# A change to a kernel

A Trainium2 kernel in Tile. Each change is traced through the code before it is run; then its result is given, and at the end why.

## The inputs

From the reference program:

~~~python
kernel_name = 'mk_decoder_preln_d1_seqx_r4_af1ab0'
~~~

The reference program's inputs, by name, type and shape:

~~~text
x: float32 [2, 512, 1024]
ctx_4096: float32 [2, 1024, 1024]
L0_attn_w_qkv: float32 [1536, 1024]
L0_attn_b_qkv: float32 [1536]
L0_attn_w_o: float32 [1024, 1024]
L0_attn_b_o: float32 [1024]
L0_xattn_x1_scale: float32 [1]
L0_xattn_x1_zp: float32 [1]
L0_xattn_x2_scale: float32 [1]
L0_xattn_x2_zp: float32 [1]
L0_ffn_W_org: float32 [1024, 1024]
L0_ffn_lora_down: float32 [8, 1024, 64]
L0_ffn_lora_up: float32 [8, 64, 1024]
L0_ffn_lora_keys: float32 [8, 128]
L0_ffn_Wq: float32 [128, 1024]
~~~

## The kernel

This version passes the check below.

~~~python
import math
from contextlib import ExitStack
import concourse.bass as bass
import concourse.tile as tile
from concourse import mybir
from concourse.masks import make_identity
from concourse._compat import with_exitstack
F32 = mybir.dt.float32
BF16 = mybir.dt.bfloat16
AF = mybir.ActivationFunctionType
ALU = mybir.AluOpType
AX = mybir.AxisListType
P = 128
B, S, D = 2, 512, 1024
NH, NKV, HD = 32, 8, 32
CTX = 1024
E, R = 8, 64
KD = 128
NT = S // P
NK = D // P
NC = NH * HD // P
KV = NKV * HD
EPS = 1e-5
QMIN, QMAX = 0.0, 255.0
ROUND = 1.5 * 2.0**23
MASKED = -1e20
BIG = 3.0e38
HALF = 128.0
IN_ORDER = {
    getattr(mybir.EngineType, n) for n in ('PE', 'DVE', 'Activation', 'Pool')
}
NS = 3
QUERIES = ((3,), (2,), (1, 0))
KEYS = ((0,), (1,), (2, 3))
SLOT_S = (3.4, 2.9, 3.8)
SLOT_T = (0.8, 1.6, 0.8)
SIDE = (3.4, 3.8, 3.2)
FILL_1 = 123.0
FILL_2 = 90.0
@with_exitstack
def kernel_body(
    ctx: ExitStack,
    tc: tile.TileContext,
    x: bass.AP,
    cx: bass.AP,
    wqT: bass.AP,
    wkvT: bass.AP,
    bqk: bass.AP,
    bv: bass.AP,
    woT: bass.AP,
    bo: bass.AP,
    qp: bass.AP,
    worgT: bass.AP,
    down: bass.AP,
    up: bass.AP,
    keysT: bass.AP,
    wqfT: bass.AP,
    cos: bass.AP,
    sin: bass.AP,
    out: bass.AP,
):
    nc = tc.nc
    ctx.enter_context(tc.manual_schedule(engines=IN_ORDER))
    stack = ctx.enter_context(ExitStack())
    pool = lambda name, bufs, on=stack, **kw: on.enter_context(tc.tile_pool(name=name, bufs=bufs, **kw))
    PSUM = bass.MemoryType.PSUM
    const = pool("const", 1)
    ring = pool("ring", 1)
    act = pool("act", 3)
    xres = pool("xres", 1)
    xnp = pool("xn", 2)
    small = pool("small", 2)
    ps_mm = pool("ps_mm", 3, space=PSUM)
    attn = ExitStack()
    kvp = pool("kv", 2, attn)
    qtp = pool("qt", 8, attn)
    rope = pool("rope", 1, attn)
    ptp = pool("pt", 1, attn)
    msp = pool("ms", 3, attn)
    rows = pool("rows", 2, attn)
    ps_sc = pool("ps_sc", 1, attn, space=PSUM)
    ps_pv = pool("ps_pv", 1, attn, space=PSUM)
    def constant(shape, name, dtype=F32):
        return const.tile(shape, dtype, tag=name, name=name)
    def load_x(dst, i):
        nc.sync.dma_start(dst, x[i * P : (i + 1) * P, :])
    xt = [xres.tile([P, D], F32, tag=f"x{t}", name=f"x0_{t}") for t in range(NT)]
    load_x(xt[0], 0)
    ident = constant([P, P], "ident")
    make_identity(nc, ident)
    identb = constant([P, P], "identb", BF16)
    nc.vector.tensor_copy(identb, ident)
    ones = constant([P, P], "ones")
    nc.gpsimd.memset(ones, 1.0)
    onesb = constant([P, P], "onesb", BF16)
    nc.gpsimd.memset(onesb, 1.0)
    power = constant([P, 1], "power")
    nc.gpsimd.memset(power, -0.5)
    mask = constant([P, S], "mask", BF16)
    nc.gpsimd.memset(mask, 0.0)
    nc.gpsimd.affine_select(
        out=mask[:, S - P :],
        in_=mask[:, S - P :],
        compare_op=ALU.is_ge,
        fill=MASKED,
        base=0,
        pattern=[[-1, P]],
        channel_multiplier=1,
    )
    spread = constant([P, P], "spread", BF16)
    nc.gpsimd.memset(spread, 1.0)
    for sign, base in ((1, -3), (-1, 5)):
        nc.gpsimd.affine_select(
            out=spread,
            in_=spread,
            compare_op=ALU.is_ge,
            fill=0.0,
            base=base,
            pattern=[[-32 * sign, 4], [0, 32]],
            channel_multiplier=sign,
        )
    terms = []
    for i in range(2):
        m = constant([P, NT, 4, 32], f"terms{i}", BF16)
        nc.gpsimd.memset(m, 0.0)
        terms.append(m)
    def load_tiles(src, name, cols, per, width, where):
        rows = src.shape[0]
        tiles = []
        for j in range(rows // P // per):
            w = where([P, per, width], f"{name}{j}")
            nc.sync.dma_start(
                w, src[j * per * P : (j + 1) * per * P, cols].rearrange("(c p) n -> p c n", p=P)
            )
            tiles.append(w)
        return lambda k: tiles[k // per][:, k % per, :]
    def load_rows(src, name, where):
        n = src.shape[1]
        return load_tiles(src, name, slice(0, n), 1024 // n, n, where)
    def ring_a(shape, name, dtype=F32):
        return ring.tile(shape, dtype, tag="a", bufs=4, name=name)
    def ring_b(shape, name, dtype=F32):
        return ring.tile(shape, dtype, tag="b", bufs=8, name=name)
    mm_pools = [ps_mm] * 3
    mm_count = [0]
    def mm(shape, name, dtype=F32):
        mm_count[0] += 1
        return mm_pools[mm_count[0] % len(mm_pools)].tile(shape, dtype, tag="mm", name=name)
    turn = [0]
    xn_done = []
    def evacuate(dst, src):
        turn[0] += 1
        if turn[0] % 2 or not xn_done or free[0]:
            nc.scalar.copy(dst, src)
        else:
            nc.vector.tensor_copy(dst, src)
    def moments(src, name):
        st = small.tile([P, 2, 6], F32, tag="bnst", name=f"st_{name}")
        for h in range(2):
            nc.vector.bn_stats(st[:, h, :], src[:, h * 512 : (h + 1) * 512])
        mv = small.tile([P, 2], F32, tag="mv", name=f"mv_{name}")
        nc.vector.bn_aggr(mv, st.rearrange("p a b -> p (a b)"))
        rstd = small.tile([P, 1], F32, tag="rstd", name=f"rstd_{name}")
        nc.vector.tensor_scalar(rstd, mv[:, 1:2], EPS, None, ALU.add)
        nc.gpsimd.tensor_tensor(rstd, rstd, power, ALU.pow)
        return mv[:, 0:1], rstd
    def normal(dst, src, mean, rstd):
        nc.vector.tensor_scalar(dst, src, mean, rstd, ALU.subtract, ALU.mult)
    def transpose_f32(dst, t, src, name):
        for g in range(NK // 4):
            ps = mm([P, 4, P], f"tr_{name}_{g}")
            for j in range(4):
                k = 4 * g + j
                nc.tensor.transpose(ps[:, j, :], src[:, k * P : (k + 1) * P], ident)
                yield 0.11
            evacuate(dst[:, 4 * g : 4 * g + 4, t * P : (t + 1) * P], ps)
    now = [0.0]
    done = {}
    def finish(key):
        done[key] = now[0]
    def ready(key, us):
        return key in done and now[0] >= done[key] + us
    queue = []
    credit = [0.0]
    at = [0.0]
    def step():
        key, gen = queue[0]
        try:
            us = next(gen)
            if us is None:
                return False
            credit[0] -= us
            now[0] += us
        except StopIteration:
            queue.pop(0)
            if key[0] != "q" and key[0] != "k":
                finish(key)
        return True
    def may_start():
        key = queue[0][0]
        if key == "post":
            return at[0] >= NC + 1.5
        return key[0] != "q" or key[1] <= at[0] + NC - 2.25
    def fill(us):
        credit[0] += us
        while queue and credit[0] > 0 and may_start():
            if not step():
                credit[0] = min(credit[0], 3.0)
                break
    def need(key):
        while key not in done:
            if any(k == key for k, _ in queue):
                step()
            else:
                side_piece()
    soon, side = [], []
    spare = [0.0]
    free = [False]
    def piece(us, fn, key=None, where=side, apart=False):
        where.append((us, fn, key, apart))
        if free[0]:
            side_piece()
    def side_piece():
        us, fn, key, _ = (soon or side).pop(0)
        fn()
        spare[0] -= us
        if key:
            finish(key)
    def side_work(us):
        spare[0] = min(spare[0], 1.0) + us
        begun = False
        while soon or (side and not (begun and side[0][3])):
            if spare[0] <= 0:
                break
            begun = begun or not soon
            side_piece()
    def force(key):
        while key not in done:
            side_piece()
    swap = [i ^ 1 for i in range(32)]
    xT, kTs, vs, qTs, wo = {}, {}, {}, {}, []
    def rotate(dst, ps, bias_col, key):
        name = "_".join(map(str, key))
        bias = bqk_sb[:, bias_col : bias_col + 1]
        bias_swapped = bsw_sb[:, bias_col : bias_col + 1]
        def first():
            sh = rope.tile([P, S], F32, tag="sh", name=f"sh_{name}")
            nc.vector.stream_shuffle(sh, ps, swap)
            nc.vector.scalar_tensor_tensor(sh, sh, bias_swapped, sin_sb, ALU.add, ALU.mult)
            def second():
                nc.vector.scalar_tensor_tensor(dst, ps, bias, cos_sb, ALU.add, ALU.mult)
                nc.vector.tensor_tensor(dst, dst, sh, ALU.add)
            soon.insert(0, (1.5, second, key, False))
        piece(1.5, first, None, soon)
    def g_project(dst, b, w, bias_col, key):
        ps = mm([P, S], "pj_" + "_".join(map(str, key)))
        for k in range(NK):
            nc.tensor.matmul(ps, w(k), xT[b][:, k, :], start=(k == 0), stop=(k == NK - 1))
            yield 0.86
        rotate(dst, ps, bias_col, key)
    def g_k(b, c):
        if b not in kTs:
            kTs[b] = kvp.tile([P, 2, S], F32, tag="kT", name=f"kT{b}")
        yield from g_project(kTs[b][:, c, :], b, wk[c], NC + c, ("k", b, c))
    def g_q(b, c):
        qTs[b, c] = qtp.tile([P, S], F32, tag="qT", name=f"qT{b}_{c}")
        yield from g_project(qTs[b, c], b, wq[c], c, ("q", b * NC + c))
        if b == B - 1:
            wo_k = ring_b([P, D], f"wo{c}")
            nc.sync.dma_start(wo_k, woT[c * P : (c + 1) * P, :])
            wo.append(wo_k)
    def g_v(b, tiles=range(NT)):
        if b not in vs:
            vs[b] = kvp.tile([P, NT, KV], F32, tag="v", name=f"v{b}")
        for t in tiles:
            ps = mm([P, KV], f"v_{b}_{t}")
            for k in range(NK):
                nc.tensor.matmul(
                    ps, xT[b][:, k, t * P : (t + 1) * P], wv(k), start=(k == 0), stop=(k == NK - 1)
                )
                yield 0.43
            nc.vector.tensor_tensor(vs[b][:, t, :], ps, bv_sb, ALU.add)
    wv = load_tiles(wkvT, "wv", slice(KV, 2 * KV), 4, KV, ring_a)
    for t in range(1, NT):
        load_x(xt[t], t)
    bv_sb = constant([P, KV], "bv_sb")
    nc.sync.dma_start(bv_sb, bv.broadcast_to([P, KV]))
    wk = [load_tiles(wkvT, f"wk{c}_", slice(c * P, (c + 1) * P), NK, P, ring_a) for c in range(2)]
    bqk_sb = constant([P, NC + 2], "bqk_sb")
    nc.sync.dma_start(bqk_sb, bqk)
    cos_sb = constant([P, S], "cos_sb")
    nc.sync.dma_start(cos_sb, cos)
    sin_sb = constant([P, S], "sin_sb")
    nc.sync.dma_start(sin_sb, sin)
    wq = [load_tiles(wqT, f"wq{c}_", slice(c * P, (c + 1) * P), NK, P, ring_b) for c in range(2)]
    x1_raw = act.tile([P, NT, D], F32, tag="act", name="x1_raw")
    for t in range(NT):
        load_x(x1_raw[:, t, :], NT + t)
    wq += [load_tiles(wqT, f"wq{c}_", slice(c * P, (c + 1) * P), NK, P, ring_b) for c in range(2, NC)]
    qp_sb = constant([P, 4], "qp_sb")
    nc.sync.dma_start(qp_sb, qp.broadcast_to([P, 4]))
    keys_sb = constant([P, E], "keys_sb")
    nc.sync.dma_start(keys_sb, keysT)
    def load_bo(name):
        t = xnp.tile([P, D], F32, tag="xn", name=name)
        nc.scalar.dma_start(t, bo.broadcast_to([P, D]))
        return t
    def run(gen):
        for _ in gen:
            pass
    xT[0] = act.tile([P, NK, S], F32, tag="act", name="xT0")
    xn0 = []
    def norm_x0(t):
        xn0.append(xnp.tile([P, D], F32, tag="xn", name=f"xn_a{t}"))
        normal(xn0[t], xt[t], *moments(xt[t], f"a{t}"))
    norm_x0(0)
    norm_x0(1)
    for t in range(NT):
        run(transpose_f32(xT[0], t, xn0[t], f"a{t}"))
        if t + 2 < NT:
            norm_x0(t + 2)
        run(g_v(0, [t]))
    xn_done.append(True)
    bsw_sb = constant([P, NC + 2], "bsw_sb")
    nc.vector.stream_shuffle(bsw_sb, bqk_sb, swap)
    bo_sb = load_bo("bo0")
    def norm_x1(t):
        mean, rstd = moments(x1_raw[:, t, :], f"a{NT + t}")
        normal(x1_raw[:, t, :], x1_raw[:, t, :], mean, rstd)
    norm_x1(0)
    norm_x1(1)
    for c in range(2):
        run(g_k(0, c))
        need(("k", 0, c))
        norm_x1(2 + c)
    run(g_q(0, 0))
    need(("q", 0))
    def add_bo(xi, bo_sb):
        nc.vector.tensor_tensor(xi, xi, bo_sb, ALU.add)
    for t in range(NT):
        piece(1.4, lambda t=t: add_bo(xt[t], bo_sb))
    inv_s = constant([P, 2], "inv_s")
    nc.vector.reciprocal(inv_s[:, 0:1], qp_sb[:, 0:1])
    nc.vector.reciprocal(inv_s[:, 1:2], qp_sb[:, 2:3])
    z_off = constant([P, 2], "z_off")
    for w in range(2):
        nc.vector.tensor_scalar(
            z_off[:, w : w + 1], qp_sb[:, 2 * w + 1 : 2 * w + 2], -1.0, HALF, ALU.mult, ALU.add
        )
    s12 = constant([P, 1], "s12")
    nc.vector.tensor_tensor(s12, qp_sb[:, 0:1], qp_sb[:, 2:3], ALU.mult)
    zs = constant([P, 2], "zs")
    nc.vector.tensor_scalar(zs, z_off, s12, None, ALU.mult)
    zz = constant([P, 1], "zz")
    nc.vector.tensor_scalar(zz, z_off[:, 0:1], zs[:, 1:2], float(CTX), ALU.mult, ALU.mult)
    def g_x1():
        xT[1] = act.tile([P, NK, S], F32, tag="act", name="xT1")
        for t in range(NT):
            yield from transpose_f32(xT[1], t, x1_raw[:, t, :], f"a{NT + t}")
    scale = 1.0 / math.sqrt(HD)
    stats, mT, invs, pts, pvs, oT = {}, {}, {}, {}, {}, {}
    def row(s):
        return slice(32 * s, 32 * s + 32)
    def scores(g, j):
        b, c = divmod(g, NC)
        if g not in stats:
            stats[g] = small.tile([P, NT, 4, 2], F32, tag="stats", name=f"stats{g}")
        sc = ps_sc.tile([P, 4, S], F32, tag="sc", name=f"sc{g}_{j}")
        parts = []
        at_col = 0
        for t in QUERIES[j]:
            klen = (t + 1) * P
            part = slice(at_col, at_col + klen)
            at_col += klen
            parts.append((t, klen, part))
            for s in range(4):
                nc.tensor.matmul(
                    sc[:, s, part],
                    qTs[b, c][row(s), t * P : (t + 1) * P],
                    kTs[b][row(s), c // 4, :klen],
                    start=True,
                    stop=True,
                )
        now[0] += 0.2 + 0.86 * at_col / S
        for s in range(4):
            for t, klen, part in parts:
                ms = msp.tile([P, S], F32, tag="ms", name=f"ms{g}_{t}_{s}")
                least = stats[g][:, t, s, 0:1]
                nc.vector.tensor_tensor_reduce(
                    out=ms[:, :klen],
                    in0=sc[:, s, part],
                    in1=mask[:, S - klen :],
                    scale=-scale,
                    scalar=BIG,
                    op0=ALU.add,
                    op1=ALU.min,
                    accum_out=least,
                )
                nc.scalar.activation(
                    ms[:, :klen],
                    ms[:, :klen],
                    AF.Exp,
                    bias=least,
                    scale=-1.0,
                    accum_out=stats[g][:, t, s, 1:2],
                )
    def split(g):
        st = stats.pop(g)
        nc.vector.reciprocal(st[:, :, :, 1], st[:, :, :, 1])
        nc.gpsimd.tensor_scalar(st[:, :, :, 0], st[:, :, :, 0], 1.0 / scale, None, ALU.mult)
        term = terms[g % 2][:, :, :, 0:6].rearrange("p t s (w i) -> p t s w i", i=3)
        nc.gpsimd.tensor_copy(term[..., 0], st)
        nc.gpsimd.tensor_tensor(st, st, term[..., 0], ALU.subtract)
        nc.gpsimd.tensor_copy(term[..., 1], st)
        nc.gpsimd.tensor_tensor(term[..., 2], st, term[..., 1], ALU.subtract)
    def turn_terms(g):
        ps = mm([P, NT, P], f"tm{g}", BF16)
        for t in range(NT):
            nc.tensor.transpose(
                ps[:, t, :], terms[g % 2][:, t, :, :].rearrange("p a b -> p (a b)"), identb
            )
        mT[g] = rows.tile([P, S], BF16, tag="mT", name=f"mT{g}")
        nc.scalar.copy(mT[g], ps.rearrange("p a b -> p (a b)"))
    def spread_sums(g):
        invs[g] = mm([P, S], f"inv{g}")
        nc.tensor.matmul(invs[g], spread, mT[g], start=True, stop=True)
    def keep_sums(g):
        inv_sb = rows.tile([P, S], F32, tag="inv", name=f"inv_sb{g}")
        nc.scalar.copy(inv_sb, invs[g])
        invs[g] = inv_sb
    def weights(g, j):
        b, c = divmod(g, NC)
        sc = ps_sc.tile([P, 4, S], F32, tag="sc", name=f"st{g}_{j}")
        parts = []
        n = 0
        for kb in KEYS[j]:
            parts.append((kb, slice(n, n + S - kb * P)))
            n += S - kb * P
        for kb, part in parts:
            for s in range(4):
                nc.tensor.matmul(
                    sc[:, s, part],
                    kTs[b][row(s), c // 4, kb * P : (kb + 1) * P],
                    qTs[b, c][row(s), kb * P :],
                    start=True,
                    stop=False,
                )
            for s in range(4):
                nc.tensor.matmul(
                    sc[:, s, part],
                    onesb[32 * s : 32 * s + 3, :],
                    mT[g][32 * s : 32 * s + 3, kb * P :],
                    start=False,
                    stop=True,
                )
        now[0] += 0.2 + 1.1 * n / S
        pt = ptp.tile([P, 4, n], F32, tag=f"pt{j}", name=f"pt{g}_{j}")
        nc.scalar.activation(pt, sc[:, :, :n], AF.Exp, scale=scale)
        for kb, part in parts:
            diagonal = pt[:, :, part.start : part.start + P]
            nc.gpsimd.affine_select(
                out=diagonal,
                in_=diagonal,
                compare_op=ALU.is_ge,
                fill=0.0,
                base=0,
                pattern=[[0, 4], [1, P]],
                channel_multiplier=-1,
            )
        pts[g, j] = pt, parts
    def attend(g, j):
        b, c = divmod(g, NC)
        if j == 0:
            pvs[g] = ps_pv.tile([P, S], F32, tag="pv", name=f"pv{g}")
        pt, parts = pts.pop((g, j))
        for kb, part in parts:
            for s in range(4):
                h = 4 * (c // 4) + s
                nc.tensor.matmul(
                    pvs[g][row(s), kb * P :],
                    vs[b][:, kb, h * HD : (h + 1) * HD],
                    pt[:, s, part],
                    start=(kb == 0),
                    stop=(kb == NT - 1),
                )
        now[0] += 0.3 + 0.86 * parts[-1][1].stop / S
        if j == NS - 1:
            if c == 0:
                oT[b] = act.tile([P, NC, S], F32, tag="act", name=f"oT{b}")
            nc.vector.tensor_tensor(oT[b][:, c, :], pvs.pop(g), invs.pop(g), ALU.mult)
    q1T, x3T, q2, corr, xs, hs = {}, {}, {}, {}, {}, {}
    row_sum = {}
    def load_ctx(b, bufs, dst, where=None):
        width = bufs[0].shape[-1]
        parts = [(k, c) for k in range(CTX // P) for c in range(0, D, width)]
        n = len(parts)
        def load(i):
            if i < n:
                k, c = parts[i]
                nc.sync.dma_start(bufs[i % len(bufs)], cx[b][k * P : (k + 1) * P, c : c + width])
        def scaled(i):
            r = bufs[i % len(bufs)]
            nc.scalar.activation(r, r, AF.Identity, bias=qp_sb[:, 3:4], scale=inv_s[:, 1:2])
        def rounded(i):
            k, c = parts[i]
            if c == 0:
                q2[b, k] = dst(k)
            r = bufs[i % len(bufs)]
            nc.vector.tensor_scalar(r, r, QMIN, QMAX, ALU.max, ALU.min)
            nc.vector.tensor_scalar(
                q2[b, k][:, c : c + width], r, ROUND, ROUND + HALF, ALU.add, ALU.subtract
            )
        def begin():
            for i in range(len(bufs)):
                load(i)
        if where is not None:
            begin()
            for i in range(n):
                where.append(lambda i=i: (scaled(i), rounded(i), load(i + len(bufs))))
        else:
            piece(0.1, begin)
            piece(0.1, lambda: None, None, side, True)
            for i in range(n):
                piece(0.3, lambda i=i: scaled(i), None, side, True)
                piece(1.5, lambda i=i: (rounded(i), load(i + len(bufs))), None, side, True)
    def g_columns(b):
        corr[b] = const.tile([P, D], F32, tag="corr", name=f"corr{b}")
        for h in range(2):
            cols = slice(h * 512, (h + 1) * 512)
            ps = mm([P, 512], f"cs{b}_{h}")
            for k in range(CTX // P):
                nc.tensor.matmul(
                    ps, onesb, q2[b, k][:, cols], start=(k == 0), stop=(k == CTX // P - 1)
                )
                yield 0.22
            nc.scalar.activation(corr[b][:, cols], ps, AF.Identity, scale=zs[:, 0:1])
    def g_tokens(b, t, h, terms_, name, how):
        cols = slice(h * 512, (h + 1) * 512)
        ps = mm([P, 512], f"{name}{b}_{t}_{h}")
        for k, (l, r) in enumerate(terms_):
            nc.tensor.matmul(
                ps, l[:, t * P : (t + 1) * P], r[:, cols], start=(k == 0), stop=(k == len(terms_) - 1)
            )
            yield 0.22 if how == "ctx" else 0.86
        xh = xs[b][t][:, cols]
        if how == "ctx":
            nc.vector.scalar_tensor_tensor(xh, ps, s12, xh, ALU.mult, ALU.add)
        else:
            nc.vector.tensor_tensor(xh, xh, ps, ALU.add)
    a1, corrections = {}, {}
    def quantize_rows(b, t):
        name = f"b{b}_{t}"
        xi = xs[b][t]
        got = {}
        def begin():
            got["m"] = moments(xi, name)
        def scaled():
            mean, rstd = got["m"]
            nc.vector.tensor_scalar(rstd, rstd, inv_s[:, 0:1], None, ALU.mult)
            off = small.tile([P, 1], F32, tag="off", name=f"off_{name}")
            nc.vector.scalar_tensor_tensor(off, mean, rstd, qp_sb[:, 1:2], ALU.mult, ALU.subtract)
            got["x"] = xnp.tile([P, D], F32, tag="xn", name=f"xn_{name}")
            nc.vector.tensor_scalar(got["x"], xi, rstd, off, ALU.mult, ALU.subtract)
        def rounded():
            xn = got["x"]
            nc.vector.tensor_scalar(xn, xn, QMIN, QMAX, ALU.max, ALU.min)
            a = small.tile([P, D], BF16, tag="a1", name=f"a1_{name}")
            nc.vector.tensor_scalar(a, xn, ROUND, ROUND + HALF, ALU.add, ALU.subtract)
            a1[b, t] = a
            got["t"] = small.tile([P, 1], F32, tag="total", bufs=NT, name=f"total_{name}")
            nc.scalar.activation(xn, a, AF.Copy, accum_out=got["t"])
        def corrected():
            total = got["t"]
            nc.vector.tensor_scalar(total, total, zs[:, 1:2], zz, ALU.mult, ALU.add)
            nc.vector.scalar_tensor_tensor(xi, xi, total, corr[b], ALU.add, ALU.add)
        piece(1.9, begin)
        piece(1.5, scaled, None, side, True)
        piece(1.5, rounded, ("a1", b, t))
        corrections[b, t] = corrected
    def g_turn_a(b, t):
        force(("a1", b, t))
        if not q1T:
            both = act.tile([P, B, NK, S], BF16, tag="act", name="q1T")
            for i in range(B):
                q1T[i] = both[:, i, :, :]
        ps = mm([P, NK, P], f"ta{b}_{t}", BF16)
        for k in range(NK):
            nc.tensor.transpose(ps[:, k, :], a1[b, t][:, k * P : (k + 1) * P], identb)
            yield 0.06
        evacuate(q1T[b][:, :, t * P : (t + 1) * P], ps)
    x3 = {}
    x3p = [xnp]
    def norm_rows(b, t):
        got = {}
        def begin():
            got["m"] = moments(xs[b][t], f"c{b}_{t}")
        def end():
            x3[b, t] = x3p[0].tile([P, D], F32, tag="xn", name=f"xn_c{b}_{t}")
            normal(x3[b, t], xs[b][t], *got["m"])
        piece(1.9, begin)
        piece(1.0, end, ("x3", b, t), side, True)
    xsums = {}
    def g_turn_x(b, t):
        force(("x3", b, t))
        if b not in x3T:
            x3T[b] = act.tile([P, NK, S], F32, tag="act", name=f"x3T{b}")
            xsums[b] = small.tile([P, NT, NK], F32, tag="xsums", name=f"xsums{b}")
        yield from transpose_f32(x3T[b], t, x3.pop((b, t)), f"c{b}_{t}")
        nc.vector.tensor_reduce(
            xsums[b][:, t, :], x3T[b][:, :, t * P : (t + 1) * P], AX.X, ALU.add
        )
    coefs = {}
    NE = E * R // P
    kscale = 1.0 / (S * math.sqrt(KD))
    def g_route(b, wqf):
        xsum = small.tile([P, NK], F32, tag="xsum", name=f"xsum{b}")
        nc.vector.tensor_reduce(xsum, xsums[b].rearrange("p t k -> p k t"), AX.X, ALU.add)
        psq = mm([P, 1], f"psq{b}")
        for k in range(NK):
            nc.tensor.matmul(
                psq, wqf(k), xsum[:, k : k + 1], start=(k == 0), stop=(k == NK - 1)
            )
            yield 0.25
        qcol = small.tile([P, 1], F32, tag="qcol", name=f"qcol{b}")
        nc.vector.tensor_copy(qcol, psq)
        qrep = small.tile([P, P], F32, tag="a1", name=f"qrep{b}")
        nc.vector.tensor_scalar(qrep, ones, qcol, None, ALU.mult)
        coefs[b] = qrep
    def g_route2(b):
        pss = mm([P, E], f"pss{b}")
        nc.tensor.matmul(pss, coefs[b], keys_sb, start=True, stop=True)
        yield 0.3
        rmax = small.tile([P, 1], F32, tag="rmax", name=f"rmax{b}")
        nc.vector.tensor_reduce(rmax, pss, AX.X, ALU.max)
        nc.vector.tensor_scalar(rmax, rmax, -kscale, None, ALU.mult)
        ex = small.tile([P, E], F32, tag="ex", name=f"ex{b}")
        rden = small.tile([P, 1], F32, tag="rden", name=f"rden{b}")
        nc.scalar.activation(ex, pss, AF.Exp, bias=rmax, scale=kscale, accum_out=rden)
        nc.vector.reciprocal(rden, rden)
        coef = small.tile([P, NE], F32, tag="coef", name=f"coef{b}")
        pairs = ex.rearrange("p (j e) -> p j e", e=2)
        for e in range(2):
            half = slice(e * R, (e + 1) * R)
            nc.vector.tensor_scalar(
                coef[half, :], pairs[half, :, e], rden[half, :], None, ALU.mult
            )
        coefs[b] = coef
    tail = {}
    def g_hidden(b, j, wdown):
        if j % 2 == 0:
            hs[b, j // 2] = tail["hs"]([P, 2, S], f"hs{b}_{j // 2}")
        ps = mm([P, S], f"h{b}_{j}")
        for k in range(NK):
            nc.tensor.matmul(
                ps,
                wdown(k)[:, j * P : (j + 1) * P],
                x3T[b][:, k, :],
                start=(k == 0),
                stop=(k == NK - 1),
            )
            yield 0.86
        nc.scalar.activation(hs[b, j // 2][:, j % 2, :], ps, AF.Copy, scale=coefs[b][:, j : j + 1])
    units = []
    w = {}
    late = []
    def unit(key, deps, fn):
        units.append((key, deps, fn))
    def load(key, deps, fn):
        def run():
            w[key[0]] = fn()
            return iter(())
        unit(key, deps, run)
    tiles = range(NT)
    def all_of(name, b):
        return [((name, b, t, h), 0.0) for t in tiles for h in range(2)]
    def W(b, t, h):
        yield from g_tokens(b, t, h, [(oT[b][:, k, :], wo[k]) for k in range(NC)], "wo", "")
        if h:
            quantize_rows(b, t)
    def C(b, t):
        corrections.pop((b, t))()
        spare[0] -= 1.6
        for h in range(2):
            yield from g_tokens(
                b, t, h, [(q1T[b][:, k, :], q2[b, k]) for k in range(NK)], "ct", "ctx"
            )
        norm_rows(b, t)
    def base(b, t, h):
        yield from g_tokens(b, t, h, [(x3T[b][:, k, :], w["org"](k)) for k in range(NK)], "wb", "")
    def up_and_out(b, t, h):
        terms_ = [(hs[b, j // 2][:, j % 2, :], w["up"](j)) for j in range(NE)]
        yield from g_tokens(b, t, h, terms_, "up", "")
        if h:
            i = b * NT + t
            nc.sync.dma_start(out[i * P : (i + 1) * P, :], xs[b][t])
    def chain_units(b, turn_us, ct_us, x_us):
        unit(("cs", b), [(("q2", b), 3.0)], lambda: g_columns(b))
        for t in tiles:
            unit(("A", b, t), [(("a1", b, t), turn_us)], lambda t=t: g_turn_a(b, t))
            unit(
                ("C", b, t),
                [(("A", b, t), ct_us), (("cs", b), 1.5)],
                lambda t=t: C(b, t),
            )
            unit(("X", b, t), [(("x3", b, t), x_us)] + all_of("W", b), lambda t=t: g_turn_x(b, t))
    def w_units(b):
        for t in tiles:
            for h in range(2):
                unit(("W", b, t, h), [], lambda t=t, h=h: W(b, t, h))
    def g_post():
        while units:
            for i, (key, deps, fn) in enumerate(units):
                if all(ready(*d) for d in deps):
                    break
            else:
                if not free[0]:
                    yield None
                    continue
                i = min(
                    range(len(units)),
                    key=lambda i: sum(d[0] not in done for d in units[i][1]),
                )
                key, deps, fn = units[i]
                for d, _ in deps:
                    force(d)
            units.pop(i)
            yield from fn()
            finish(key)
            if free[0] and late:
                late.pop(0)()
    def q_work(i):
        return (("q", i), g_q(i // NC, i % NC))
    queue += [q_work(1), q_work(2), ("x1", g_x1()), q_work(3), ("v1", g_v(1)), (("k", 1, 0), g_k(1, 0))]
    queue += [q_work(i) for i in range(4, B * NC - 2)]
    queue += [(("k", 1, 1), g_k(1, 1))] + [q_work(i) for i in range(B * NC - 2, B * NC)]
    q2_tiles = {}
    def into(b):
        def dst(k):
            if k % 2 == 0:
                q2_tiles[b, k // 2] = (ring_a if b == 0 else tail["q2"])(
                    [P, 2, D], f"q2_{b}_{k // 2}", BF16
                )
            return q2_tiles[b, k // 2][:, k % 2, :]
        return dst
    fill(3.0)
    spare[0] = credit[0] = 0.0
    last = B * NC
    slots = sum(SLOT_S) + sum(SLOT_T)
    rate = FILL_1 / (NC * slots + SLOT_S[0] + SLOT_T[0] + SLOT_S[1] + SLOT_T[1])
    for g in range(last + 1):
        for j in range(NS):
            at[0] = g + j / NS
            if g == NC + 1 and j == 2:
                rate = FILL_2 / ((NC - 1) * slots + SLOT_S[2] + SLOT_T[2])
            if g < last:
                if j == 0:
                    need(("q", g))
                    if g == NC:
                        need(("k", 1, 0))
                    if g == NC + NC // 2:
                        need(("k", 1, 1))
                scores(g, j)
            fill(rate * SLOT_S[j])
            if j == 1 and g:
                spread_sums(g - 1)
            now_kb = (g - 2, NS - 1) if j == 0 else (g - 1, j - 1)
            last_kb = (g - 2, j + 1) if j < 2 else (g - 1, 0)
            if now_kb[0] >= 0:
                weights(*now_kb)
            if last_kb[0] >= 0:
                attend(*last_kb)
            if j == 1 and g:
                keep_sums(g - 1)
            side_work(SIDE[j])
            if j == 0 and g:
                turn_terms(g - 1)
            fill(rate * SLOT_T[j])
        if g < last:
            split(g)
        if g == 2:
            raws = [xnp.tile([P, D], F32, tag="xn", name=f"ctx_raw{i}") for i in range(2)]
            load_ctx(0, raws, into(0))
            piece(0.1, lambda: None, ("q2", 0))
        if g == NC - 1:
            xs[0] = xt
            chain_units(0, 2.0, 1.5, 2.0)
            w_units(0)
            queue.append(("post", g_post()))
    weights(last - 1, NS - 1)
    attend(last - 1, NS - 2)
    attend(last - 1, NS - 1)
    while soon or side:
        side_piece()
    attn.close()
    free[0] = True
    tailp = pool("tail", 1)
    ps_tail = pool("ps_tail", 5, space=PSUM)
    mm_pools[:] = [ps_mm, ps_tail, ps_tail, ps_mm, ps_tail, ps_tail, ps_mm, ps_tail]
    x3p[0] = pool("tail_x3", 2)
    def in_tail(tag, bufs):
        return lambda shape, name, dtype=F32: tailp.tile(shape, dtype, tag=tag, bufs=bufs, name=name)
    tail["q2"] = in_tail("q2", 4)
    tail["hs"] = in_tail("hs", 4)
    tail_x = in_tail("x1", 4)
    raw_tile = in_tail("raw", 4)
    qf_tile = in_tail("qf", 1)
    xs[1] = []
    bo_sb = load_bo("bo1")
    for t in range(NT):
        xi = tail_x([P, D], f"x1_{t}")
        load_x(xi, NT + t)
        xs[1].append(xi)
    raws = [raw_tile([P, S], f"raw{i}") for i in range(4)]
    for t in range(NT):
        late.append(lambda t=t: add_bo(xs[1][t], bo_sb))
    late.pop(0)()
    load_ctx(1, raws, into(1), late)
    late.append(lambda: finish(("q2", 1)))
    rest = units[:]
    units.clear()
    chain_units(1, 5.0, 3.0, 5.0)
    units.extend(rest)
    w_units(1)
    load(("org",), all_of("W", 1), lambda: load_rows(worgT, "worg", ring_b))
    load(("qf",), all_of("W", 1), lambda: load_rows(wqfT, "wqf", qf_tile))
    load(("down",), [(("C", 0, t), 0.0) for t in tiles], lambda: load_rows(down, "down", ring_a))
    for b in range(B):
        for t in tiles:
            for h in range(2):
                unit(
                    ("B", b, t, h),
                    [(("X", b, t), 4.0), (("org",), 0.0)],
                    lambda b=b, t=t, h=h: base(b, t, h),
                )
    for b in range(B):
        all_x = [(("X", b, t), 4.0) for t in tiles]
        unit(("R1", b), all_x + [(("qf",), 8.0)], lambda b=b: g_route(b, w["qf"]))
        unit(("R2", b), [(("R1", b), 4.0)], lambda b=b: g_route2(b))
    all_b = all_of("B", 0) + all_of("B", 1)
    load(("up",), all_b, lambda: load_rows(up, "up", ring_b))
    for b in range(B):
        for j in range(NE):
            unit(
                ("H", b, j),
                [(("R2", b), 0.0), (("down",), 0.0)],
                lambda b=b, j=j: g_hidden(b, j, w["down"]),
            )
    for b in range(B):
        for t in tiles:
            for h in range(2):
                unit(
                    ("U", b, t, h),
                    [(("H", b, NE - 1), 2.0), (("up",), 0.0)],
                    lambda b=b, t=t, h=h: up_and_out(b, t, h),
                )
    queue.append(("post", g_post()))
    while queue:
        step()
    for fn in late:
        fn()
_OUTS = [((B * S, D), "float32")]
def _layout(i):
    import numpy as np
    f32 = np.float32
    w, bias = np.asarray(i["L0_attn_w_qkv"]), np.asarray(i["L0_attn_b_qkv"])
    heads = [4 * (4 * (c // 4) + s) + c % 4 for c in range(NC) for s in range(4)]
    perm = np.concatenate([np.arange(h * HD, (h + 1) * HD) for h in heads])
    qd = NH * HD
    inv_freq = 1.0 / np.power(f32(10000.0), np.arange(0, HD, 2, dtype=f32) / f32(HD))
    ang = np.arange(S, dtype=f32)[None, :] * inv_freq.astype(f32)[:, None]
    cos = np.tile(np.repeat(np.cos(ang), 2, axis=0), (P // HD, 1))
    sign = np.tile(np.array([-1.0, 1.0], f32), P // 2)[:, None]
    sin = np.tile(np.repeat(np.sin(ang), 2, axis=0), (P // HD, 1)) * sign
    qk_bias = np.concatenate([bias[:qd][perm], bias[qd : qd + KV]])
    given = {
        "x": np.asarray(i["x"]).reshape(B * S, D),
        "ctx": np.asarray(i["ctx_4096"]),
        "wqT": w[:qd][perm].T,
        "wkvT": w[qd:].T,
        "bqk": qk_bias.reshape(NC + 2, P).T,
        "bv": bias[qd + KV :].reshape(1, KV),
        "woT": np.asarray(i["L0_attn_w_o"]).T[perm],
        "bo": np.asarray(i["L0_attn_b_o"]).reshape(1, D),
        "qp": np.concatenate(
            [np.asarray(i[f"L0_xattn_{n}"]).reshape(1) for n in ("x1_scale", "x1_zp", "x2_scale", "x2_zp")]
        ).reshape(1, 4),
        "worgT": np.asarray(i["L0_ffn_W_org"]).T,
        "down": np.asarray(i["L0_ffn_lora_down"]).transpose(1, 0, 2).reshape(D, E * R),
        "up": np.asarray(i["L0_ffn_lora_up"]).reshape(E * R, D),
        "keysT": np.asarray(i["L0_ffn_lora_keys"]).T,
        "wqfT": np.asarray(i["L0_ffn_Wq"]).T,
        "cos": cos.astype(f32),
        "sin": sin.astype(f32),
    }
    return {f"in_{n}_dram": np.ascontiguousarray(a) for n, a in given.items()}
def kernel(**inputs):
    import numpy as _np
    import concourse.bacc as _bacc
    import concourse.tile as _tile
    from concourse import mybir as _mybir
    from concourse.bass_utils import run_bass_kernel_spmd as _run
    nc = _bacc.Bacc("TRN2", target_bir_lowering=False, num_devices=1)
    arrays = _layout(inputs)
    args = []
    for name, a in arrays.items():
        args.append(nc.dram_tensor(name, a.shape, _mybir.dt.from_np(a.dtype), kind="ExternalInput").ap())
    for i, (shape, dtype) in enumerate(_OUTS):
        dt = _mybir.dt.from_np(_np.dtype(dtype))
        args.append(nc.dram_tensor(f"out_{i}_dram", shape, dt, kind="ExternalOutput").ap())
    with _tile.TileContext(nc) as tc:
        kernel_body(tc, *args)
    r = _run(nc, [arrays], core_ids=[0])
    return r.results[0]["out_0_dram"].reshape(B, S, D)
~~~

## The check

Each version is built for the chip and then run in the instruction-level simulator with its race detector on. The run must end, and the outputs must be finite and agree with the reference within bounds. A version can fail by a data race, a semaphore race, a deadlock, NaN or inf, wrong values, a read of memory that it has not written, or a refusal by the build. The simulator fills memory that was never written with NaN and refuses most reads of bytes that still belong to an earlier tile. Tile gives a tile its slot at its first write; tiles of one tag take their slots in the order in which the code first writes them, while other ready work may be reordered; a deadlock over slots is found when the kernel is built.

## Change 1, to the kernel above

~~~diff
--- before.py
+++ after.py
@@ -35,8 +35,8 @@
 SLOT_S = (3.4, 2.9, 3.8)
 SLOT_T = (0.8, 1.6, 0.8)
 SIDE = (3.4, 3.8, 3.2)
-FILL_1 = 123.0
-FILL_2 = 90.0
+FILL_1 = 113.0
+FILL_2 = 80.0
 @with_exitstack
 def kernel_body(
     ctx: ExitStack,
~~~

### Trace

1. The diff has one hunk. `FILL_1` goes from 123.0 to 113.0 and `FILL_2` from 90.0 to 80.0. Both feed only `rate`, so they set how much of `queue` (q, k, v, x1 and post work) is traced at each `fill`. No shape, tag or operand changes. What moves is the trace position of PE work relative to `scores`, `weights` and `side_work`, on engines that `manual_schedule(engines=IN_ORDER)` keeps in traced order.

2. Rates. `slots` = 10.1 + 3.2 = 13.3 and the divisor is 8·13.3 + 8.7 = 115.1. The first rate drops from 1.0687 to 0.9818. Within a g, fills reach 3.4, 4.2, 7.1, 8.7, 12.5 and 13.3 units past 13.3g. `side_work` comes after the fills at 3.4, 7.1 and 12.5.

3. Queue costs: q1 and q2 13.76, x1 3.52, q3 6.88 (24.16), v1 13.76 (37.92), k(1,0) 6.88 (44.80), q4 to q13 68.8 (113.60), k(1,1) up to 120.48. The opening `fill(3.0)` traces four steps, 3.44, and credit is then zeroed. `may_start` holds nothing here: q13 needs at ≥ 7.25 and begins near unit 105, late in g=7.

4. Tag "act", 3 buffers: does oT0 get a slot? It is first written at g=2, j=1, after about 33 units of work. x1, the last reader of `x1_raw`, ends at 17.28. That closes. q1T needs xT1, whose q readers precede "post" in `queue`. That closes as well.

5. Tag "qT", 8 buffers: a slower fill only starts q(i) later, and `weights(i-8, 2)` is then already traced. `need(("q", g))` forces any late one. Closed.

6. Tag "a", `bufs=4`: the slots hold wv0, wv1, wk0_0 and wk1_0. `into(0)` puts four q2_0 tiles in the same tag. They stay live until the `cs` and `C` units, which run in post. So q2_0_3 can only take the slot of wk1_0, whose last reader is `g_k(1, 1)`. Are those matmuls traced before q2_0_3's first write?

7. When is q2_0_3 first written? `load_ctx(0, ...)` is queued after g=2: `begin`, one empty piece, then eight scaled/rounded pairs, all but `begin` marked apart. `not (begun and side[0][3])` admits one apart piece per `side_work`. With no skip: begin g3j0, empty j1, s0 j2; r0, s1, r1 in g4; s2, r2, s3 in g5; r3, s4, r4 in g6; s5, r5, s6 in g7; r6 at g8 j0. Piece r6 has k=6, so `dst(6)` makes q2_0_3 and DVE writes it.

8. Does `spare` cause a skip? At the new rate each rotate costs 3.0 in `soon`, and rotates land at g3j0, g3j2, g4j0, g4j2, g5j1, g5j2, g6j1, g6j2, g7j1 and g7j2. Spare after each call:
   - g3: 1.3, 4.7, 0.9
   - g4: -0.2, 3.3, -0.3
   - g5: 2.8, 0.3, 0.2
   - g6: 2.1, 1.5, -0.3
   - g7: 2.8, 0.3, 0.2

   Before each side piece spare is at least 0.5, so nothing is skipped. r6 runs at g8 j0 with 3.6.

9. When is k(1,1)'s last matmul traced? It needs a budget above 120.48 - 0.86 - 3.44 = 116.18. At the old rate that is unit 108.7, inside the g8 j0 fill (109.8), just before r6. At the new rate it is unit 118.3, reached only by the g8 j2 fill (118.9). At g8 j0 only 107.8 is available, so the queue is still in q13 and k(1,1) has not begun. `need(("k", 1, 1))` acts only at g=12.

10. Is there a real cycle? DVE's r6 waits for release of wk1_0, which waits for k(1,1)'s matmuls. On PE those follow `scores(8, 1)` and that slot's `weights`. Both take the single `ps_sc` buffer, so the `weights` tile waits until the `tensor_tensor_reduce` reads of `scores(8, 1)` finish. Those reads are DVE work traced after r6. DVE waits on PE and PE waits on DVE. `manual_schedule(engines=IN_ORDER)` keeps DVE in traced order, so DVE cannot pass r6.

11. Other q2_0 tiles: r0 at g4 and r2 at g5 need v1 (unit 35, g=2) and r4 at g6 needs k(1,0) (unit 42, g=3). All three close. Leftover post units at the end are kept by `rest = units[:]`; W(0) has no deps and precedes W(1), so "org" cannot displace `wo` early.

12. The slower fill moves the last read of wk1_0 two slots past the first write of the tile that must reuse it. The ordering is fixed by the Python trace, so the cycle exists on every schedule. The forecast is a slot deadlock, found when the kernel is built.

Verdict before the run: it deadlocks (chance of passing: 4 in 100).

### Result

The version deadlocked.

~~~text
DeadlockException: Deadlock detected!
Tile q2_0_3_1862 (needed by I-1864, InstTensorScalarPtr from kernel.py::510) is waiting for a slot of tag 'a' of pool 'ring' (bufs=4); all of that tag's slots are held by q2_0_0_1123, q2_0_1_1362, q2_0_2_1618, wk1_0_144.
Tile wo6_2073 (needed by I-2074, InstDMACopy from kernel.py::270) is waiting for a slot of tag 'b' of pool 'ring' (bufs=8); all of that tag's slots are held by wo0_1403, wo1_1514, wo2_1590, wo3_1702, wo4_1780, wo5_1891, wq6_0_169, wq7_0_171.
Tile st7_0_1898 (needed by I-1899, InstMatmult from kernel.py::441) is waiting for a slot of tag 'sc' of pool 'ps_sc' (bufs=1); all of that tag's slots are held by sc8_1_1873.
If the tiles on a line above must be live at the same time, raise bufs= for their tag or give some of them another tag.
  line 910, in kernel: with _tile.TileContext(nc) as tc:
~~~

## Trying a fix

Steps 6, 7, 9 and 10 found it: q2_0_3_1862, needed by I-1864, waits behind wk1_0_144 in tag 'a', while st7_0_1898 waits for sc8_1_1873. The repair must trace k(1,1) before r6; taking q12's place in the queue does that and keeps both lower fills.

~~~diff
--- before.py
+++ after.py
@@ -732,6 +732,6 @@
         return (("q", i), g_q(i // NC, i % NC))
     queue += [q_work(1), q_work(2), ("x1", g_x1()), q_work(3), ("v1", g_v(1)), (("k", 1, 0), g_k(1, 0))]
-    queue += [q_work(i) for i in range(4, B * NC - 2)]
-    queue += [(("k", 1, 1), g_k(1, 1))] + [q_work(i) for i in range(B * NC - 2, B * NC)]
+    queue += [q_work(i) for i in range(4, B * NC - 4)]
+    queue += [(("k", 1, 1), g_k(1, 1))] + [q_work(i) for i in range(B * NC - 4, B * NC)]
     q2_tiles = {}
     def into(b):
~~~

The last k(1,1) matmul now needs about 102.4 units and is traced in the g7 j2 fill, before r6 at g8 j0. It costs 6.88 and one rotate like q12, so the side pieces keep their places. The remaining risk is the smaller post budget, about 62 units against 78 of work: two x3 tiles may still hold tag "xn" when bo1 is loaded, though X(0,0) should follow W(0,3,1) on PE and release one. Chance of passing: 77 in 100.

The patched version passed the check.

The run confirms that tracing k(1,1) in q12's place closes the slot cycle, and that nothing hidden behind it fails with the smaller post budget; the patched version was not run on a chip. The patch cures the fault. It gives up the earlier places of q12 and q13, each traced 6.88 later. The post budget of about 62 units in the try is too low. The first rate holds until `g == NC + 1` and `j == 2`, which is slot unit 128.4, and gives 126.1 by then. The work queued before post needs 130.8, so post gets about 75 of its 78 units. "The repair must trace k(1,1) before r6" is too strong: a slot outside tag 'a' for q2_0_3 would also break the wait.

## Why change 1 failed

The deciding rule is the code's: `manual_schedule(engines=IN_ORDER)` keeps DVE and PE in traced order, so a write that waits for a slot holds up all that DVE has behind it.

`load_ctx` pieces follow `SIDE`, not `rate`. Before the change the last read of k(1,1) was traced at unit 108.7, inside the fill up to 109.8 that precedes the piece, so the read was traced about one unit before the end of that fill.

On a chip. The build stops while the instructions are being ordered, so no program exists and nothing reaches a chip.

The trace in hindsight. The forecast was right, by the right cause. Steps 6 to 10 decided it. Recounted were the queue sums to 120.48, the opening 3.44 and the units 108.7 and 118.3; they agree. Two details are off and change nothing: step 2 gives the old rate as 1.0687 where 123/115.1 is 1.0686, and step 10 puts all of k(1,1)'s matmuls behind that slot's `weights`, while the first two are traced in the g8 j1 fill before it. The last one, which releases `wk1_0`, does lie behind it. The doubts closed in steps 4, 5 and 11 do not appear in the message; the patched version supports them at these rates.

To carry over. When a pacing constant moves one traced work stream but not another that shares a ring of slots, compute the trace position of the last read of each old tile and of the first write that reuses its slot. Then check whether the engines that keep traced order can still reach that last read.
